# Query/key split moved to VectorE straight from PSUM, and attention-output evacuation regrouped from per pair to per batch element

A Trainium2 kernel in raw Bass, reviewed for correctness before it was run.

## The reference

~~~python
import numpy as np
import jax
import jax.numpy as jnp
def _softmax(x, axis=-1):
    return jax.nn.softmax(x, axis=axis)
def _gelu(x):
    return jax.nn.gelu(x, approximate=True)
def _silu(x):
    return jax.nn.silu(x)
def _sigmoid(x):
    return jax.nn.sigmoid(x)
def _layernorm(x, axis=-1, eps=1e-05):
    m = jnp.mean(x, axis=axis, keepdims=True)
    v = jnp.var(x, axis=axis, keepdims=True)
    return (x - m) / jnp.sqrt(v + eps)
def _scatter_add(tgt, idx, src, axis=0):
    return tgt.at[idx].add(src)
def _segment_sum(src, seg, n):
    return jax.ops.segment_sum(src, seg, n)
kernel_name = 'mk_flamingo_gated_d1_seqx_r8_e848cc'
def setup_inputs(seed: int=0):
    np.random.seed(seed)
    _w = jnp.asarray
    def _rec_inputs():
        import jax
        import jax.numpy as jnp
        _rk = jax.random.key(seed)
        x = 4.136e-05 + 0.9999 * jax.random.normal(jax.random.fold_in(_rk, 1), (32, 128, 128), jnp.float32)
        _lenS = 128 - jax.random.randint(jax.random.fold_in(_rk, 7), (32,), 0, max(1, 128 // 4) + 1, jnp.int32)
        _lenS2 = 128 - jax.random.randint(jax.random.fold_in(_rk, 8), (32,), 0, max(1, 128 // 4) + 1, jnp.int32)
        _ctx_2048P = jax.random.normal(jax.random.fold_in(_rk, 11), (32, 16, 256), jnp.float32)
        _ctx_2048c = jax.random.dirichlet(jax.random.fold_in(_rk, 511), 0.3 * jnp.ones((16,), jnp.float32), (32, 128))
        _ctx_2048t = jnp.einsum('bsk,bkd->bsd', _ctx_2048c, _ctx_2048P)
        _ctx_2048t = _ctx_2048t * jax.lax.rsqrt(jnp.mean(jnp.square(_ctx_2048t)) + 1e-12) * 0.953939
        ctx_2048 = -0.000392918 + 0.999932 * (_ctx_2048t + 0.3 * jax.random.normal(jax.random.fold_in(_rk, 611), (32, 128, 256), jnp.float32))
        itok_Bx1_68_817 = jax.random.randint(jax.random.fold_in(_rk, 12), (32, 1), 68, 818, jnp.int32)
        _g = jax.random.normal(jax.random.fold_in(_rk, 9001), (2, 1), jnp.float32)
        _g = jnp.sign(_g) * jnp.maximum(jnp.abs(_g), 1.0) + (_g == 0) * 1.0
        g_xattn = _g[0]
        g_ffn = _g[1]
        return (x, ctx_2048, itok_Bx1_68_817, g_xattn, g_ffn)
    x, ctx_2048, itok_Bx1_68_817, g_xattn, g_ffn = _rec_inputs()
    def _L0_xattn_setup():
        import jax, jax.numpy as jnp
        import numpy as np
        UNITS = 128
        NUM_HEADS = 16
        MASK_VALUE = -1000000000000.0
        def _split_heads(x, n):
            B, S, D = x.shape
            return x.reshape(B, S, n, D // n).transpose(0, 2, 1, 3)
        key = jax.random.key(seed)
        k1, k2, k3, k4 = jax.random.split(key, 4)
        B, S = (8, 128)
        memory = jax.random.normal(k1, (B, S, 2 * UNITS), dtype=jnp.float32)
        query = jax.random.normal(k2, (B, S, UNITS), dtype=jnp.float32)
        b = jax.random.normal(k3, (S,), dtype=jnp.float32)
        seq_len = jax.random.randint(k4, (B, 1), 0, S, dtype=jnp.int32)
        return {'memory': memory, 'query': query, 'b': b, 'seq_len': seq_len}
    _L0_xattn_all = _L0_xattn_setup()
    _L0_xattn_in = {k: v for k, v in _L0_xattn_all.items() if k in ('b',)}
    del _L0_xattn_all
    def _L0_ffn_setup():
        import jax, jax.numpy as jnp
        import numpy as np
        B, S, D_MODEL, D_FF, E, R, TOP_K = (4, 256, 128, 512, 8, 16, 2)
        key = jax.random.key(seed)
        ks = jax.random.split(key, 9)
        sd = 1.0 / np.sqrt(D_MODEL)
        return {'hidden_states': jax.random.normal(ks[0], (B, S, D_MODEL), jnp.float32), 'wi': jax.random.normal(ks[1], (D_FF, D_MODEL), jnp.float32) * sd, 'bi': jax.random.normal(ks[2], (D_FF,), jnp.float32) * 0.01, 'wo': jax.random.normal(ks[3], (D_MODEL, D_FF), jnp.float32) * (1.0 / np.sqrt(D_FF)), 'bo': jax.random.normal(ks[4], (D_MODEL,), jnp.float32) * 0.01, 'lora_A': jax.random.normal(ks[5], (E, R, D_MODEL), jnp.float32) * sd, 'lora_B': jax.random.normal(ks[6], (E, D_FF, R), jnp.float32) * 0.02, 'gate_w': jax.random.normal(ks[7], (E, D_MODEL), jnp.float32) * sd, 'gate_b': jax.random.normal(ks[8], (E,), jnp.float32) * 0.01}
    _L0_ffn_all = _L0_ffn_setup()
    _L0_ffn_in = {k: v for k, v in _L0_ffn_all.items() if k in ('wi', 'bi', 'wo', 'bo', 'lora_A', 'lora_B', 'gate_w', 'gate_b')}
    del _L0_ffn_all
    return {'x': x, 'ctx_2048': ctx_2048, 'itok_Bx1_68_817': itok_Bx1_68_817, 'g_xattn': g_xattn, 'g_ffn': g_ffn, 'L0_xattn_b': _L0_xattn_in['b'], 'L0_ffn_wi': _L0_ffn_in['wi'], 'L0_ffn_bi': _L0_ffn_in['bi'], 'L0_ffn_wo': _L0_ffn_in['wo'], 'L0_ffn_bo': _L0_ffn_in['bo'], 'L0_ffn_lora_A': _L0_ffn_in['lora_A'], 'L0_ffn_lora_B': _L0_ffn_in['lora_B'], 'L0_ffn_gate_w': _L0_ffn_in['gate_w'], 'L0_ffn_gate_b': _L0_ffn_in['gate_b']}
def reference(x, ctx_2048, itok_Bx1_68_817, g_xattn, g_ffn, L0_xattn_b, L0_ffn_wi, L0_ffn_bi, L0_ffn_wo, L0_ffn_bo, L0_ffn_lora_A, L0_ffn_lora_B, L0_ffn_gate_w, L0_ffn_gate_b):
    import jax
    import jax.numpy as jnp
    def _L0_xattn_ref(memory, query, b, seq_len):
        import jax, jax.numpy as jnp
        import numpy as np
        UNITS = 128
        NUM_HEADS = 16
        MASK_VALUE = -1000000000000.0
        def _split_heads(x, n):
            B, S, D = x.shape
            return x.reshape(B, S, n, D // n).transpose(0, 2, 1, 3)
        B, S, _ = query.shape
        dh = UNITS // NUM_HEADS
        k_mem, v_mem = jnp.split(memory, 2, axis=2)
        Q = _split_heads(query, NUM_HEADS) * dh ** (-0.5)
        Kh = _split_heads(k_mem, NUM_HEADS)
        Vh = _split_heads(v_mem, NUM_HEADS)
        logits = jnp.einsum('bhqd,bhkd->bhqk', Q, Kh) + b
        valid = (jnp.arange(S)[None, :] < seq_len[:, 0:1]).astype(jnp.float32)
        logits = logits + MASK_VALUE * (1.0 - valid)[:, None, None, :]
        weights = jax.nn.softmax(logits, axis=-1)
        out = jnp.einsum('bhqk,bhkd->bhqd', weights, Vh)
        return out.transpose(0, 2, 1, 3).reshape(B, S, UNITS)
    def _L0_ffn_ref(hidden_states, wi, bi, wo, bo, lora_A, lora_B, gate_w, gate_b):
        import jax, jax.numpy as jnp
        import numpy as np
        B, S, D_MODEL, D_FF, E, R, TOP_K = (4, 256, 128, 512, 8, 16, 2)
        logits = jnp.einsum('bsd,ed->bse', hidden_states, gate_w) + gate_b
        scores = jax.nn.softmax(logits, axis=-1)
        top_v, top_i = jax.lax.top_k(scores, TOP_K)
        val_sum = top_v.sum(axis=-1)
        out = jnp.zeros_like(hidden_states)
        for e in range(E):
            count = (top_i == e).sum(axis=-1).astype(hidden_states.dtype)
            gate = count * val_sum
            inter = jnp.einsum('bsd,fd->bsf', hidden_states, wi) + bi + jnp.einsum('bsr,fr->bsf', jnp.einsum('bsd,rd->bsr', hidden_states, lora_A[e]), lora_B[e])
            h = jax.nn.relu(inter)
            expert_out = jnp.einsum('bsf,df->bsd', h, wo) + bo
            out = out + gate[..., None] * expert_out
        return out
    x = x + jnp.tanh(g_xattn[0]) * _L0_xattn_ref(ctx_2048, _layernorm(x, axis=-1), L0_xattn_b, itok_Bx1_68_817)
    x = x + jnp.tanh(g_ffn[0]) * _L0_ffn_ref(_layernorm(x, axis=-1), L0_ffn_wi, L0_ffn_bi, L0_ffn_wo, L0_ffn_bo, L0_ffn_lora_A, L0_ffn_lora_B, L0_ffn_gate_w, L0_ffn_gate_b)
    return x
_drawn_inputs = setup_inputs
def setup_inputs(seed=0):
    import zlib
    import numpy as np
    out = dict(_drawn_inputs(seed))
    spreads = {}
    factors = {'L0_ffn_bi': 8.0, 'L0_ffn_bo': 6.976, 'L0_ffn_gate_b': 8.0}
    for name, (base, spread) in spreads.items():
        noise = np.random.default_rng([zlib.crc32(name.encode()), seed]).standard_normal(out[name].shape)
        drawn = base * np.exp(spread * noise) if base else spread * noise
        out[name] = jnp.asarray(drawn.astype(out[name].dtype))
    for name, factor in factors.items():
        out[name] = (out[name] * factor).astype(out[name].dtype)
    return out
~~~

## The kernel before

This version passed the check below.

Parts that the change does not touch are left out, as marked.

~~~python
from contextlib import ExitStack
import concourse.bass as bass
from concourse import mybir
ALU = mybir.AluOpType
ACT = mybir.ActivationFunctionType
AX = mybir.AxisListType
F32 = mybir.dt.float32
F32R = mybir.dt.float32r
BF16 = mybir.dt.bfloat16
I32 = mybir.dt.int32
MASK = -1.0e12
EPS = 1.0e-5
QPART = [0, 0, 1, 1, 0, 2]
KPART = [0, 1, 0, 1, 2, 0]
STEP = 8
BIAS_ROW = 6
MAX_ROW = 7
PARTS = 3
def flamingo(nc, x, ctx, seq_len, g_xattn, g_ffn, b, wi, bi, wo, bo, lora_a, lora_b, gate_w, gate_b, out):
    B, S, D = x.shape
    H = 16
    DH = D // H
    F = wi.shape[0]
    E, R, _ = lora_a.shape
    FC = F // 128
    PAIRS = B // 2
    QUADS = B // 4
    SLOTS = 4
    HP = H // 2
    ROWS = 2 * DH
    CH = 4
    G = 4
    GT = 4
    GROUPS = B // GT
    UW = E * R + E
    LINES = 2
    NV = 4
    es = ExitStack()
    with es:
        def sb(name, shape, dt):
            return es.enter_context(nc.sbuf_tensor(name, shape, dt))
        def psum(name, shape, dt):
            return es.enter_context(nc.psum_tensor(name, shape, dt))
        def sem(name):
            return es.enter_context(nc.semaphore(name))
        X = sb("X", [128, B, D], F32)
        KV = sb("KV", [128, B, 2 * D], F32)
# ... lines 48 to 65 left out
        pattern = sb("pattern", [B, PARTS * ROWS], BF16)
        stats = sb("stats", [128, B, 6], F32)
        mv = sb("mv", [128, B, 2], F32)
        veps = sb("veps", [128, B], F32)
        rstd = sb("rstd", [128, B], F32)
        qmul = sb("qmul", [128, B], F32)
        qadd = sb("qadd", [128, B], F32)
        xhat = sb("xhat", [128, 2, 2, D], F32)
        kperm = sb("kperm", [128, 2, 2, D], F32)
        full = sb("full", [128, 512], F32)
        rest = sb("rest", [128, 2, 512], F32)
        part = sb("part", [128, 2, 2 * PARTS, 512], BF16)
        negmax = sb("negmax", [128, 2, 2, H], F32)
        max_rest = sb("max_rest", [128, 2, H], F32)
        max_part = sb("max_part", [128, 2, 2, 128], BF16)
        max_rows = sb("max_rows", [128, 2, 256], BF16)
        probs = sb("probs", [128, 4, 512], F32)
        vpad = sb("vpad", [128, NV, CH * 128], F32)
        o_rows = sb("o_rows", [128, 2, 512], F32)
        rsum = sb("rsum", [128, 2 * H], F32)
        wi_in = sb("wi_in", [128, FC, D], F32)
        wo_in = sb("wo_in", [128, FC * 128], F32)
        b_in = sb("b_in", [128, FC, E, R], F32)
        a_in = sb("a_in", [128, D], F32)
        gw_in = sb("gw_in", [E, D], F32)
        wiT = sb("wiT", [128, FC, 128], F32)
        woT = sb("woT", [128, FC, 128], F32)
        bT = sb("bT", [128, FC, 128], F32)
# ... lines 94 to 121 left out
        stack = lent.enter_context(nc.sbuf_tensor("stack", [128, SLOTS, HP, 1024], BF16))
# ... lines 123 to 169 left out
        s_pow = sem("s_pow")
        s_scale = sem("s_scale")
        s_add = sem("s_add")
        s_kperm = sem("s_kperm")
        s_xhat = sem("s_xhat")
        s_kperm0 = sem("s_kperm0")
        s_xhat0 = sem("s_xhat0")
        s_qkT = sem("s_qkT")
        s_t1 = sem("s_t1")
        s_full = sem("s_full")
        s_rest = sem("s_rest")
        s_t2 = sem("s_t2")
        s_t3 = sem("s_t3")
        s_stack = [sem(f"s_stack{i}") for i in range(2 * SLOTS)]
        s_maxrow = [sem(f"s_maxrow{i}") for i in range(4)]
        s_sc1 = sem("s_sc1")
        s_max = sem("s_max")
        s_msplit = sem("s_msplit")
        s_mT = sem("s_mT")
# ... lines 189 to 191 left out
        s_vpad = sem("s_vpad")
        s_pv = sem("s_pv")
        s_oc = sem("s_oc")
        s_oT = sem("s_oT")
        s_norm = sem("s_norm")
# ... lines 197 to 220 left out
        LEAD = 2
        LAG = 5
        FILL = 1024
        WEIGHTS_AT = PAIRS - 3
        BATCHES = [(0, 2), (2, 4), (4, 8), (8, 12)] + [(n, n + 4) for n in range(12, B, 4)]
        NNORM = 2
        NMS = 4
        NST2 = 10
        NGATE = 21
        NFIN = GT
        FILLS = (2, 4, 4, 4)
        ONES = 1.0 + 16256 / 8388608
        BN_AT = []
# ... lines 234 to 238 left out
        def score_rows(u):
            a = 64 * (u // 2)
            return slice(a, a + 64), u % 2
        def pair_part(i, p):
            return part[:, (p // 2) % 2, i:i + PARTS + 1:PARTS, 256 * (p % 2):256 * (p % 2) + 256]
        def transposed(p):
# ... lines 245 to 253 left out
        def products(p, r):
# ... lines 255 to 257 left out
            return dst[:, :, :, c0:c0 + 256], part[:, t, first:first + step + 1:step, c0:c0 + 256]
        def halves(t):
            return t.rearrange("p (s c) -> p s c", s=2)
        def v_window(n, c, g):
# ... lines 262 to 273 left out
        def _(sp):
# ... lines 275 to 279 left out
            def load_v(lo, hi):
                sp.dma_start(KV[:, lo:hi, D:2 * D], ctx_t[:, lo:hi, D:2 * D]).then_inc(s_v[0 if lo == 0 else 1], 16)
            def load_kv(k):
                lo, hi = BATCHES[k]
# ... lines 284 to 289 left out
            def clear_max(Q):
                if Q >= SLOTS:
                    sp.wait_ge(s_sc2, 4 * CH * (Q - SLOTS + 1))
                else:
                    sp.wait_ge(s_ones[Q], FILLS[Q])
# ... lines 295 to 304 left out
            def pair_to_stack(p, i):
                sp.wait_ge((s_t1, s_t2, s_t3)[i], p + 1)
                for r in residues(i)[0:1 if i == 1 and p < LEAD else None]:
                    sp.dma_start(*products(p, r)).then_inc(s_stack[p % len(s_stack)], 16)
# ... lines 309 to 375 left out
        def _(pool):
            pool.memset(half_neg[:, :], -0.5).then_inc(s_half, 1)
            pool.memset(zerosb[:, :].bitcast(F32), 0.0).then_inc(s_zeros, 1)
            pool.memset(slot_words(0)[:, 2048:4096], ONES).then_inc(s_ones[0], 1)
            pool.memset(ident[:, :], 0.0).then_inc(s_ident, 1)
            pool.wait_ge(s_ident, 1)
            pool.affine_select(out=ident[:, :], in_=ident[:, :], compare_op=ALU.not_equal, fill=1.0, base=0,
# ... lines 383 to 404 left out
            def bias_split():
                pool.wait_ge(s_bias, 2)
                pool.tensor_copy(bias_part[:, 0, :], bias_rows[:, :]).then_inc(s_bias, 1)
                pool.wait_ge(s_bias, 3)
                pool.tensor_tensor(bias_rest[:, :], bias_rows[:, :], bias_part[:, 0, :], ALU.subtract).then_inc(s_bias, 1)
                pool.wait_ge(s_bias, 4)
                pool.tensor_copy(bias_part[:, 1, :], bias_rest[:, :]).then_inc(s_bias, 1)
                pool.wait_ge(s_bias, 5)
                pool.tensor_tensor(bias_part[:, 2, :], bias_rest[:, :], bias_part[:, 1, :], ALU.subtract).then_inc(s_bias, 1)
            def power(k):
                lo, hi = BATCHES[k]
# ... lines 416 to 434 left out
            def place_v(n):
                if n < 12:
                    pool.wait_ge(s_v[0 if n < 4 else 1], 16)
                else:
                    pool.wait_ge(s_kv[batch_of(n)], 16)
                if n >= NV:
                    pool.wait_ge(s_pv, CH * (n - NV + 1))
                else:
                    pool.wait_ge(s_vone, CH)
                v = KV[:, n, D:2 * D].rearrange("p (b g c d) -> p b g c d", b=2, g=G, c=2)
                dst = vpad[:, n % NV, :].rearrange("p (b c g w) -> p b g c w", b=2, c=2, g=G)
                for c in range(2):
                    pool.tensor_copy(dst[:, :, :, c, v_column(c):v_column(c) + DH], v[:, :, :, c, :]).then_inc(s_vpad, 1)
            def first_rest(p):
                pool.wait_ge(s_full, p - LEAD + 1)
                pool.wait_ge(s_t2, p - 1)
                pool.wait_ge(s_t3, p - 1)
                pool.tensor_tensor(halves(rest[:, p % 2, :]), halves(full[:, :]), pair_part(0, p),
                                   ALU.subtract).then_inc(s_rest, 1)
            def third_part(p):
                pool.wait_ge(s_t2, p + 1)
                if p == LEAD:
                    pool.wait_ge(s_t3, LEAD)
                pool.tensor_tensor(pair_part(2, p), halves(rest[:, p % 2, :]), pair_part(1, p),
                                   ALU.subtract).then_inc(s_t3, 1)
            def split_max(p):
                src = negmax[:, p % 2, :, :].rearrange("p i (a h) -> p i a h", a=2)
                rest_of = max_rest[:, :, :].rearrange("p i (a h) -> p i a h", a=2)
                parts = max_part[:, p % 2, :, :].rearrange("p i (a t h) -> p i a t h", a=2, h=HP)
                o = NMS * p
                pool.wait_ge(s_max, 2 * CH * (p + 1))
                if p == 0:
                    pool.wait_ge(s_dve_const, 3)
# ... lines 468 to 470 left out
                pool.wait_ge(s_msplit, o + 1)
                pool.tensor_tensor(rest_of, src, parts[:, :, :, 0, :], ALU.subtract).then_inc(s_msplit, 1)
                pool.wait_ge(s_msplit, o + 2)
                pool.tensor_copy(parts[:, :, :, 1, :], rest_of).then_inc(s_msplit, 1)
                pool.wait_ge(s_msplit, o + 3)
                pool.tensor_tensor(parts[:, :, :, 2, :], rest_of, parts[:, :, :, 1, :],
                                   ALU.subtract).then_inc(s_msplit, 1)
            def weight_low(whole, parts, ready):
                pool.wait_ge(s_wTc, ready)
                pool.tensor_tensor(parts[:, 1, :, :], whole[:, :, :], parts[:, 0, :, :], ALU.subtract).then_inc(s_w_lo, 1)
            def rsqrt2(g):
                pool.wait_ge(s_stat2, NST2 * g + 9)
                pool.tensor_tensor(rstd2[:, :], veps2[:, :], half_neg[:, 0:GT], ALU.pow).then_inc(s_pow2, 1)
            def x_low(g):
                pool.wait_ge(s_x_hi, g + 1)
                pool.tensor_tensor(x_part[:, g % 2, 1, :], xT[:, g % 2, :], x_part[:, g % 2, 0, :],
                                   ALU.subtract).then_inc(s_x_lo, 1)
            def make_base(g):
                pool.wait_ge(s_gate, NGATE * (g + 1))
# ... lines 490 to 503 left out
            for k in range(4):
                pool.memset(slot_words(1)[:, FILL * k:FILL * (k + 1)], ONES).then_inc(s_ones[1], 1)
            permute_k(2)
            power(2)
            normalise(2)
            pool.memset(identb[:, :], 0.0).then_inc(s_identb, 1)
            pool.wait_ge(s_identb, 1)
            pool.affine_select(out=identb[:, :], in_=identb[:, :], compare_op=ALU.not_equal, fill=1.0, base=0,
                               pattern=[[-1, 128]], channel_multiplier=1).then_inc(s_identb, 1)
            first_rest(2)
            permute_k(3)
            normalise(3)
            third_part(2)
            pool.memset(bias_line[:, 512 * LINES:].bitcast(F32), 0.0).then_inc(s_blank, 1)
            pool.iota(first[:, :], pattern=[[-1, E]], base=E, channel_multiplier=0,
                      allow_small_or_imprecise_dtypes=True).then_inc(s_first, 1)
            power(3)
            for q in range(PAIRS + 3):
                if 0 <= q - 1 < PAIRS:
                    split_max(q - 1)
                if q + 4 < PAIRS:
                    permute_k(q + 4)
                if q == 0:
                    first_rest(3)
                if q == PAIRS:
                    rsqrt2(0)
                if q == 2:
                    place_v(0)
                if 2 <= q and 2 * q - 3 < B:
                    place_v(2 * q - 3)
                if q + 4 < PAIRS:
                    normalise(q + 4)
                if 0 < q and q + 3 < PAIRS:
                    first_rest(q + 3)
                if 2 <= q and 2 * q - 2 < B:
                    place_v(2 * q - 2)
                if q == PAIRS:
                    rsqrt2(1)
                if 1 < q and q % 2 == 1 and q // 2 + 4 < len(BATCHES):
                    power(q // 2 + 4)
                if q + 3 < PAIRS:
                    third_part(q + 3)
                if q == 1:
# ... lines 547 to 549 left out
                if q == WEIGHTS_AT + 2:
                    weight_low(bT, b_part, 5)
                if q == PAIRS + 1:
                    rsqrt2(2)
                    x_low(0)
# ... lines 555 to 561 left out
        def _(act):
# ... lines 563 to 568 left out
            def share_of_copies(p):
                act.wait_ge(s_t2, p + 1)
                act.wait_ge(s_ones[p // 2], FILLS[p // 2])
                for r in residues(1)[1:]:
                    act.dma_start(*products(p, r)).then_inc(s_stack[p % len(s_stack)], 16)
            def copy_line(Q):
                act.wait_ge(s_lineT, Q + 1)
                act.activation(bias_line[:, 512 * Q:512 * Q + 512], bank[4 + 2 * Q][0:ROWS, :], ACT.Copy).then_inc(s_line, 1)
            def later_lines(i):
                act.wait_ge(s_bias, 6)
# ... lines 579 to 589 left out
            def ones_beside_v():
                act.wait_ge(s_vzero, 1)
                for c in range(CH):
                    at = 128 * c + v_column(c) + DH
                    act.activation(vpad[:, :, at:at + 97:32], half_neg[:, 0:4 * NV].rearrange("p (n g) -> p n g", n=NV),
                                   ACT.Copy, bias=1.0, scale=0.0).then_inc(s_vone, 1)
            def normalise_first(p):
                act.wait_ge(s_add, 1)
# ... lines 598 to 602 left out
            def permute_k(p):
                act.wait_ge(s_kv[p], 16)
                for i in range(2):
                    act.activation(kperm[:, p % 2, i, :].rearrange("p (a d h) -> p a d h", a=2, d=DH),
                                   KV[:, 2 * p + i, 0:D].rearrange("p (a h d) -> p a d h", a=2, d=DH),
                                   ACT.Copy).then_inc(s_kperm0, 1)
            def copy_weights(i):
                dst = (wiT, woT, bT)[i][:, :, :].rearrange("p c f -> p (c f)") if i < 3 else agT[:, :]
                act.wait_ge(s_wT, i + 1)
                act.activation(dst, qk_t[:, 0:dst.shape[1]], ACT.Copy).then_inc(s_wTc, 1)
                if i in (0, 2):
                    hi = (wi_part, None, b_part)[i][:, 0, :, :].rearrange("p c f -> p (c f)")
                    act.activation(hi, qk_t[:, :], ACT.Copy).then_inc(s_wTc, 1)
            def first_part(p):
                act.wait_ge(s_qkT, p + 1)
                if p >= 4:
                    act.wait_ge(s_stack[(p - 4) % len(s_stack)], stack_done(p - 4))
                act.activation(pair_part(0, p), halves(transposed(p)[:, :]), ACT.Copy).then_inc(s_t1, 1)
            def float_copy(p):
                act.wait_ge(s_rest, p)
                act.activation(full[:, :], qk_t[:, :], ACT.Copy).then_inc(s_full, 1)
            def second_part(p):
                act.wait_ge(s_rest, p + 1)
                act.activation(pair_part(1, p), halves(rest[:, p % 2, :]), ACT.Copy).then_inc(s_t2, 1)
            def exps(n, c):
                i = CH * n + c
                act.wait_ge(s_sc2, i + 1)
                if i >= 4:
                    act.wait_ge(s_pv, i - 3)
                act.activation(probs[:, i % 4, :], sc2[i % 2][:, :], ACT.Exp).then_inc(s_exp, 1)
            def copy_o(p):
                act.wait_ge(s_pv, 2 * CH * (p + 1))
                if p >= 2:
                    act.wait_ge(s_oT, p - 1)
                act.activation(o_rows[:, p % 2, :], o_acc[:, :], ACT.Copy).then_inc(s_oc, 1)
            def copy_max(p):
                act.wait_ge(s_mT, p + 1)
                if p >= 2:
                    act.wait_ge(s_maxrow[(p - 2) % 4], 16 * ((p - 2) // 4 + 1))
                act.activation(max_rows[:, p % 2, :], bank_max[:, 0:256], ACT.Copy).then_inc(s_mTc, 1)
            def normalise(g):
                act.wait_ge(s_stat2, NST2 * (g + 1))
                act.wait_ge(s_pow2, g + 1)
                if g >= 1:
# ... lines 647 to 650 left out
            def copy_xT(g):
                act.wait_ge(s_xT, g + 1)
                if g >= 2:
                    act.wait_ge(s_ug, g - 1)
                    act.wait_ge(s_x_lo, g - 1)
                act.activation(xT[:, g % 2, :], qk_t[:, :], ACT.Copy).then_inc(s_xTc, 1)
            def x_high(g):
                act.wait_ge(s_xTc, g + 1)
                if g >= 2:
                    act.wait_ge(s_d, FC * (g - 1))
                act.activation(x_part[:, g % 2, 0, :], xT[:, g % 2, :], ACT.Copy).then_inc(s_x_hi, 1)
            def gate_exp(g):
                act.wait_ge(s_gate, NGATE * g + 4)
                act.activation(lexp[:, :, :], lsh[:, :, :], ACT.Exp).then_inc(s_gexp, 1)
            def copy_uT(g):
                for i, src in enumerate((qk_t, o_t)):
                    act.wait_ge(s_uT, 2 * g + i + 1)
                    if g >= 1:
                        act.wait_ge(s_d, FC * g)
                    act.activation(u_part[:, i, 0, :], src[:, :], ACT.Copy).then_inc(s_uTc, 1)
            def relu(g, c):
                i = FC * g + c
# ... lines 673 to 682 left out
            second_part(0)
            copy_line(0)
            share_of_copies(0)
            first_part(1)
            ones_beside_v()
            second_part(1)
            share_of_copies(1)
            copy_line(1)
            first_part(2)
            float_copy(2)
            ones_in_slot(2, 2)
            second_part(2)
            ones_in_slot(2, 3)
            load_gates()
            later_lines(0)
            for q in range(PAIRS + 3):
                for i in range(2):
                    n = 2 * q + i - LAG
                    for c in range(CH):
                        if 0 <= n < B:
                            exps(n, c)
                        if c == 1 and n % 2 == 0 and 2 <= n <= B:
                            copy_o(n // 2 - 1)
                        if i == 0:
                            if c == 2 and q + 3 < PAIRS:
                                first_part(q + 3)
                            if c == 3 and 0 <= q - 1 < PAIRS:
                                copy_max(q - 1)
                            if c == 3 and q + 3 < PAIRS:
                                float_copy(q + 3)
                        else:
                            if c == 2 and q + 3 < PAIRS:
                                second_part(q + 3)
                        if (q, i, c) == (0, 0, 3):
                            later_lines(1)
                            ones_in_slot(3, 0)
                        if (q, i, c) == (0, 1, 2):
                            later_lines(2)
                            ones_in_slot(3, 1)
# ... lines 722 to 759 left out
                    copy_uT(g + 1)
                if g + 2 < GROUPS:
                    gate_exp(g + 2)
        @block.tensor
        def _(pe):
            pe.wait_ge(s_ident, 2)
            def transpose_weights(k):
                if k == 0:
                    pe.wait_ge(s_w, 16 * 11)
                    pe.wait_ge(s_full, PAIRS - LEAD)
                else:
                    pe.wait_ge(s_wTc, (2, 3, 5, 6)[k - 1])
                if k == 3:
                    pe.transpose(qk_t[:, 0:128], a_in[:, :], ident[:, :])
                    mm = pe.transpose(qk_t[:, 128:UW], gw_in[:, :], ident[0:E, 0:E])
                elif k == 4:
                    pe.wait_ge(s_shift, 2)
                    for c in range(FC):
                        mm = pe.matmul(qk_t[:, 0:D], bi_wide[:, c, :], woT[:, c, :], start=(c == 0), stop=(c == FC - 1))
                else:
                    for c in range(FC):
                        src = (wi_in[:, c, :], wo_in[:, c * 128:(c + 1) * 128],
                               b_in[:, c, :, :].rearrange("p e r -> p (e r)"))[k]
                        mm = pe.transpose(qk_t[:, c * 128:(c + 1) * 128], src, ident[:, :])
                mm.then_inc(s_wT, 1)
            def transpose_k(p):
                if p < LEAD:
                    pe.wait_ge(s_kperm0, 2 * (p + 1))
                else:
                    pe.wait_ge(s_kperm, 2 * (p - LEAD + 1))
                    if p == LEAD:
                        pe.wait_ge(s_rest, 1)
                    else:
                        pe.wait_ge(s_full, p - LEAD)
                for i in range(2):
                    pe.transpose(transposed(p)[:, 256 + i * 128:256 + (i + 1) * 128], kperm[:, p % 2, i, :], ident[:, :])
            def transpose_q(p):
                if p < LEAD:
                    pe.wait_ge(s_xhat0, 2 * (p + 1))
                else:
                    pe.wait_ge(s_xhat, 2 * (p - LEAD + 1))
                for i in range(2):
                    mm = pe.transpose(transposed(p)[:, i * 128:(i + 1) * 128], xhat[:, p % 2, i, :], ident[:, :])
                mm.then_inc(s_qkT, 1)
            def place_bias(Q):
                if Q == 0:
                    pe.wait_ge(s_bias, 6)
                    pe.wait_ge(s_place, 3)
                for j in range(4):
                    for i in range(PARTS):
                        mm = pe.matmul(bank[4 + 2 * Q][0:ROWS, j * 128:(j + 1) * 128],
                                       place[:, 4 * Q + j, i * ROWS:(i + 1) * ROWS], bias_part[:, i, :],
                                       start=(i == 0), stop=(i == PARTS - 1))
                mm.then_inc(s_lineT, 1)
            def scores(m, n, c):
                first, second = 0 <= m < B, 0 <= n < B
# ... lines 816 to 821 left out
                if second:
# ... lines 823 to 825 left out
                    if k == 0:
                        pe.wait_ge(s_rest, LEAD)
                    if k >= 2:
                        pe.wait_ge(s_exp, k - 1)
                for j in range(G):
                    if first:
# ... lines 832 to 834 left out
                        if j == G - 1:
                            mm.then_inc(s_sc1, 1)
                    if second:
                        (at, h0), q0, t = score_rows(UNITS2[c]), (n % 4) * 128, (n // 4) % SLOTS
                        mm = pe.matmul(sc2[k % 2][:, j * 128:(j + 1) * 128], stack[at, t, h0 + 2 * j, 512 + q0:640 + q0],
                                       stack[at, t, h0 + 2 * j, q0:q0 + 128], start=True, stop=True)
                        if j == G - 1:
                            mm.then_inc(s_sc2, 1)
            def transpose_max(p):
                pe.wait_ge(s_msplit, NMS * (p + 1))
                if p == 0:
                    pe.wait_ge(s_identb, 2)
                else:
                    pe.wait_ge(s_mTc, p)
                for i in range(2):
                    mm = pe.transpose(bank_max[:, i * 128:(i + 1) * 128], max_part[:, p % 2, i, :], identb[:, :])
                mm.then_inc(s_mT, 1)
            def weigh_v(n, c):
                i = CH * n + c
                if c == 0:
                    pe.wait_ge(s_vpad, 2 * (n + 1))
                    if n == 0:
                        pe.wait_ge(s_line, LINES)
                    elif n % 2 == 0:
                        pe.wait_ge(s_oc, n // 2)
                pe.wait_ge(s_exp, i + 1)
                c0 = 256 * (n % 2) + 128 * (c // 2)
                for j in range(G):
                    mm = pe.matmul(o_acc[32 * j:32 * j + 32, c0:c0 + 128], v_window(n, UNITS2[c], j),
                                   probs[:, i % 4, j * 128:(j + 1) * 128], start=(c % 2 == 0),
                                   stop=(c % 2 == 1))
                mm.then_inc(s_pv, 1)
            def transpose_o(p):
                pe.wait_ge(s_oc, p + 1)
                if p >= 1:
                    pe.wait_ge(s_norm, NNORM * p)
                for i in range(4):
                    mm = pe.transpose(o_t[:, i * 128:(i + 1) * 128], o_rows[:, p % 2, i * 128:(i + 1) * 128], ident[:, :])
                mm.then_inc(s_oT, 1)
            def transpose_x(g):
                pe.wait_ge(s_xh2, GT * (g + 1))
                if g == 0:
                    pe.wait_ge(s_shift, 3)
                elif g == 1:
                    pe.wait_ge(s_xTc, 1)
                elif g >= 2:
                    pe.wait_ge(s_u_lo, 2 * g - 3)
                for t in range(GT):
                    mm = pe.transpose(qk_t[:, t * 128:(t + 1) * 128], xhat2[:, t, :], ident[:, :])
                mm.then_inc(s_xT, 1)
            def lora_and_gates(g):
                pe.wait_ge(s_xTc, g + 1)
                if g >= 1:
                    pe.wait_ge(s_u, 4 * g)
                else:
                    pe.wait_ge(s_max, CH * B)
                for t in range(GT):
                    c0 = (t % 2) * UW
                    mm = pe.matmul(ug_bank(t)[:, c0:c0 + UW], xT[:, g % 2, t * 128:(t + 1) * 128], agT[:, :],
                                   start=True, stop=True)
                mm.then_inc(s_ug, 1)
            def transpose_u(g):
                for i, dst in enumerate((qk_t, o_t)):
# ... lines 898 to 902 left out
                    else:
                        pe.wait_ge(s_norm, NNORM * PAIRS)
                    for t in range(GT):
                        mm = pe.transpose(dst[:, t * 128:(t + 1) * 128],
                                          u[:, i, t, :, :].rearrange("p e r -> p (e r)"), ident[:, :])
                    mm.then_inc(s_uT, 1)
            def three(dst, w, v, start, stop, closed=False):
                for k, (a, b) in enumerate(((0, 0), (0, 1), (1, 0))):
# ... lines 911 to 932 left out
            def out_weights(g):
# ... lines 934 to 936 left out
                for t in range(GT):
                    for c in range(FC):
                        mm = pe.matmul(bank_out[:, t * 128:(t + 1) * 128], hsum[:, c, t * 128:(t + 1) * 128], woT[:, c, :],
                                       start=(c == 0), stop=(c == FC - 1))
                mm.then_inc(s_o, 1)
            def behind(j):
                if 0 <= j < CH * B:
# ... lines 944 to 952 left out
            for q in range(PAIRS + 3):
                for i in range(2):
                    m, n = 2 * q + i, 2 * q + i - LAG
                    for c in range(CH):
                        if c == 3:
                            behind(CH * n)
                        scores(m, n, c)
                        if i == 0 and q + 3 < PAIRS:
                            if c == 0:
                                transpose_k(q + 3)
                            if c == 2:
                                transpose_q(q + 3)
                        if c == 3 and n % 2 == 0 and 2 <= n <= B:
                            transpose_o(n // 2 - 1)
                        if c != 2:
                            behind(CH * n + c - 2)
                        if i == 0 and c == 2 and 0 <= q - 1 < PAIRS:
                            transpose_max(q - 1)
                        if c == 2 and 0 <= 2 * (q - WEIGHTS_AT) + i < 5:
                            transpose_weights(2 * (q - WEIGHTS_AT) + i)
                        at = (q - PAIRS, i, c)
                        if at == (0, 1, 1):
                            transpose_x(0)
# ... lines 976 to 999 left out
        def _(dve):
# ... lines 1001 to 1027 left out
            def normalise(p):
                dve.wait_ge(s_scale, p + 1)
                for i in range(2):
                    n = 2 * p + i
                    dve.tensor_scalar(xhat[:, p % 2, i, :].rearrange("p (a d h) -> p a d h", a=2, d=DH),
                                      X[:, n, :].rearrange("p (a h d) -> p a d h", a=2, d=DH),
                                      mv[:, n, 0:1], qmul[:, n:n + 1], ALU.subtract, ALU.mult).then_inc(s_xhat0, 1)
            def first_rest(p):
                dve.wait_ge(s_t1, p + 1)
                dve.tensor_tensor(halves(rest[:, p % 2, :]), halves(transposed(p)[:, :]), pair_part(0, p),
                                  ALU.subtract).then_inc(s_rest, 1)
            def third_part(p):
                dve.wait_ge(s_t2, p + 1)
                dve.tensor_tensor(pair_part(2, p), halves(rest[:, p % 2, :]), pair_part(1, p),
                                  ALU.subtract).then_inc(s_t3, 1)
            dve.memset(slot_words(0)[:, 0:2048], ONES).then_inc(s_ones[0], 1)
            moments_of(0)
            dve.wait_ge(s_col, 16)
            dve.tensor_copy(seq_colf[:, :], seq_col[:, :]).then_inc(s_dve_const, 1)
# ... lines 1047 to 1053 left out
            dve.memset(max_part[:, :, :, :], 0.0).then_inc(s_dve_const, 1)
            first_rest(0)
            for n in range(4, 6):
                stats_of(n)
            third_part(0)
            for n in range(6, 8):
                stats_of(n)
            for n in range(4, 8):
                aggregate(n)
            variances(2)
            first_rest(1)
            scale(2)
            third_part(1)
            for k in range(2):
                dve.memset(slot_words(2)[:, FILL * k:FILL * (k + 1)], ONES).then_inc(s_ones[2], 1)
            def row_max(n, c):
                i, p = CH * n + c, n // 2
                dve.wait_ge(s_sc1, i + 1)
                if n % 2 == 0 and c == 0 and p >= 2:
                    dve.wait_ge(s_msplit, NMS * (p - 2) + 2)
                u = UNITS1[c]
                dve.tensor_reduce(negmax[:, p % 2, n % 2, 8 * (u // 2) + u % 2:8 * (u // 2) + u % 2 + 7:2], bank_cols(sc1[i % 2]), AX.X, ALU.max,
                                  negate=True).then_inc(s_max, 1)
            def add_attention(p, step):
                heads = o_t[:, :].rearrange("p (i u w) -> p i u w", i=2, w=2 * DH)
                if step == 0:
                    dve.wait_ge(s_oT, p + 1)
                    dve.reciprocal(rsum[:, :], o_t[:, :].rearrange("p (u w) -> p u w", w=2 * DH)[:, :, DH]).then_inc(s_norm, 1)
                else:
                    if p == 0:
                        dve.wait_ge(s_tanh, 1)
                    dve.wait_ge(s_norm, NNORM * p + 1)
                    dve.scalar_tensor_tensor(
                        out=KV[:, 2 * p:2 * p + 2, 0:D].rearrange("p i (u d) -> p i u d", d=DH), in0=heads[:, :, :, 0:DH],
                        scalar=tanh_g[:, 0:1],
                        in1=rsum[:, :].rearrange("p (i u) -> p i u", i=2)[:, :, :, None].to_broadcast([128, 2, H, DH]),
                        op0=ALU.mult, op1=ALU.mult).then_inc(s_norm, 1)
            def residual(g):
                dve.wait_ge(s_norm, NNORM * 2 * (g + 1))
                dve.tensor_tensor(X[:, GT * g:GT * (g + 1), :], X[:, GT * g:GT * (g + 1), :],
                                  KV[:, GT * g:GT * (g + 1), 0:D], ALU.add).then_inc(s_xadd, 1)
# ... lines 1095 to 1184 left out
            def u_low(g):
                for k, src in enumerate((qk_t, o_t)):
                    dve.wait_ge(s_uTc, 2 * g + k + 1)
                    dve.tensor_tensor(u_part[:, k, 1, :], src[:, :], u_part[:, k, 0, :],
                                      ALU.subtract).then_inc(s_u_lo, 1)
            def finish(g):
                dve.wait_ge(s_base, g + 1)
# ... lines 1192 to 1195 left out
                    dve.scalar_tensor_tensor(out=res[:, g % 2, t, :], in0=bank_out[:, t * 128:(t + 1) * 128],
                                             scalar=gate[:, g % 2, t:t + 1], in1=base[:, t, :], op0=ALU.mult,
                                             op1=ALU.add).then_inc(s_fin, 1)
            for q in range(PAIRS + 4):
                for i in range(2):
                    m, n = 2 * q + i, 2 * q + i - LAG
                    for c in range(CH):
                        if 0 <= m < B:
                            row_max(m, c)
                        if (i, c) in ((0, 1), (0, 2)) and 0 <= q - 4 < PAIRS:
                            add_attention(q - 4, c - 1)
                        if (q, i, c) == (0, 0, 0):
                            for k in range(*BATCHES[3]):
                                stats_of(k)
                        if (q, i, c) == (0, 0, 2):
                            for k in range(*BATCHES[3]):
                                aggregate(k)
                            variances(3)
                        if (q, i, c) == (0, 1, 0):
                            scale(3)
                        later = 12 + 2 * q + (i if q % 2 == 0 else c - 1)
                        if q == 1:
                            later = 12 + c
                        if q >= 1 and later < B and (c == 2 if q % 2 == 0 else i == 1 if q == 1 else i == 0 and c in (1, 2)):
                            stats_of(later)
                            aggregate(later)
# ... lines 1222 to 1296 left out
_INS = ["x", "ctx_2048", "itok_Bx1_68_817", "g_xattn", "g_ffn", "L0_xattn_b", "L0_ffn_wi", "L0_ffn_bi", "L0_ffn_wo",
        "L0_ffn_bo", "L0_ffn_lora_A", "L0_ffn_lora_B", "L0_ffn_gate_w", "L0_ffn_gate_b"]
def kernel(**inputs):
# ... lines 1300 to 1305 left out
    for name in _INS:
        a = _np.ascontiguousarray(inputs[name])
        arrays[f"in_{name}_dram"] = a
        args.append(nc.dram_tensor(f"in_{name}_dram", a.shape, _mybir.dt.from_np(a.dtype), kind="ExternalInput").ap())
    shape = inputs["x"].shape
    args.append(nc.dram_tensor("out_0_dram", shape, _mybir.dt.float32, kind="ExternalOutput").ap())
# ... lines 1312 to 1315 left out
~~~

## The change

The change drops the fp32 staging copy `full`. VectorE now forms the first remainder of every pair directly from the transposed PSUM tile, which frees ScalarE of `float_copy` and GpSimd of `first_rest`. Attention output leaves `o_acc` one batch element at a time, through four 256-column `o_rows` slots, so evacuation and the back-transpose start earlier. Semaphore counts for `s_oc` and `s_oT` are rescaled to match.

~~~diff
--- before.py
+++ after.py
@@ -71,18 +71,17 @@
         qmul = sb("qmul", [128, B], F32)
         qadd = sb("qadd", [128, B], F32)
         xhat = sb("xhat", [128, 2, 2, D], F32)
         kperm = sb("kperm", [128, 2, 2, D], F32)
-        full = sb("full", [128, 512], F32)
         rest = sb("rest", [128, 2, 512], F32)
         part = sb("part", [128, 2, 2 * PARTS, 512], BF16)
         negmax = sb("negmax", [128, 2, 2, H], F32)
         max_rest = sb("max_rest", [128, 2, H], F32)
         max_part = sb("max_part", [128, 2, 2, 128], BF16)
         max_rows = sb("max_rows", [128, 2, 256], BF16)
         probs = sb("probs", [128, 4, 512], F32)
         vpad = sb("vpad", [128, NV, CH * 128], F32)
-        o_rows = sb("o_rows", [128, 2, 512], F32)
+        o_rows = sb("o_rows", [128, 4, 256], F32)
         rsum = sb("rsum", [128, 2 * H], F32)
         wi_in = sb("wi_in", [128, FC, D], F32)
         wo_in = sb("wo_in", [128, FC * 128], F32)
         b_in = sb("b_in", [128, FC, E, R], F32)
@@ -175,9 +174,8 @@
         s_kperm0 = sem("s_kperm0")
         s_xhat0 = sem("s_xhat0")
         s_qkT = sem("s_qkT")
         s_t1 = sem("s_t1")
-        s_full = sem("s_full")
         s_rest = sem("s_rest")
         s_t2 = sem("s_t2")
         s_t3 = sem("s_t3")
         s_stack = [sem(f"s_stack{i}") for i in range(2 * SLOTS)]
@@ -444,14 +442,8 @@
                 v = KV[:, n, D:2 * D].rearrange("p (b g c d) -> p b g c d", b=2, g=G, c=2)
                 dst = vpad[:, n % NV, :].rearrange("p (b c g w) -> p b g c w", b=2, c=2, g=G)
                 for c in range(2):
                     pool.tensor_copy(dst[:, :, :, c, v_column(c):v_column(c) + DH], v[:, :, :, c, :]).then_inc(s_vpad, 1)
-            def first_rest(p):
-                pool.wait_ge(s_full, p - LEAD + 1)
-                pool.wait_ge(s_t2, p - 1)
-                pool.wait_ge(s_t3, p - 1)
-                pool.tensor_tensor(halves(rest[:, p % 2, :]), halves(full[:, :]), pair_part(0, p),
-                                   ALU.subtract).then_inc(s_rest, 1)
             def third_part(p):
                 pool.wait_ge(s_t2, p + 1)
                 if p == LEAD:
                     pool.wait_ge(s_t3, LEAD)
@@ -509,9 +501,8 @@
             pool.memset(identb[:, :], 0.0).then_inc(s_identb, 1)
             pool.wait_ge(s_identb, 1)
             pool.affine_select(out=identb[:, :], in_=identb[:, :], compare_op=ALU.not_equal, fill=1.0, base=0,
                                pattern=[[-1, 128]], channel_multiplier=1).then_inc(s_identb, 1)
-            first_rest(2)
             permute_k(3)
             normalise(3)
             third_part(2)
             pool.memset(bias_line[:, 512 * LINES:].bitcast(F32), 0.0).then_inc(s_blank, 1)
@@ -522,20 +513,16 @@
                 if 0 <= q - 1 < PAIRS:
                     split_max(q - 1)
                 if q + 4 < PAIRS:
                     permute_k(q + 4)
-                if q == 0:
-                    first_rest(3)
                 if q == PAIRS:
                     rsqrt2(0)
                 if q == 2:
                     place_v(0)
                 if 2 <= q and 2 * q - 3 < B:
                     place_v(2 * q - 3)
                 if q + 4 < PAIRS:
                     normalise(q + 4)
-                if 0 < q and q + 3 < PAIRS:
-                    first_rest(q + 3)
                 if 2 <= q and 2 * q - 2 < B:
                     place_v(2 * q - 2)
                 if q == PAIRS:
                     rsqrt2(1)
@@ -617,11 +604,8 @@
                 act.wait_ge(s_qkT, p + 1)
                 if p >= 4:
                     act.wait_ge(s_stack[(p - 4) % len(s_stack)], stack_done(p - 4))
                 act.activation(pair_part(0, p), halves(transposed(p)[:, :]), ACT.Copy).then_inc(s_t1, 1)
-            def float_copy(p):
-                act.wait_ge(s_rest, p)
-                act.activation(full[:, :], qk_t[:, :], ACT.Copy).then_inc(s_full, 1)
             def second_part(p):
                 act.wait_ge(s_rest, p + 1)
                 act.activation(pair_part(1, p), halves(rest[:, p % 2, :]), ACT.Copy).then_inc(s_t2, 1)
             def exps(n, c):
@@ -629,13 +613,13 @@
                 act.wait_ge(s_sc2, i + 1)
                 if i >= 4:
                     act.wait_ge(s_pv, i - 3)
                 act.activation(probs[:, i % 4, :], sc2[i % 2][:, :], ACT.Exp).then_inc(s_exp, 1)
-            def copy_o(p):
-                act.wait_ge(s_pv, 2 * CH * (p + 1))
-                if p >= 2:
-                    act.wait_ge(s_oT, p - 1)
-                act.activation(o_rows[:, p % 2, :], o_acc[:, :], ACT.Copy).then_inc(s_oc, 1)
+            def copy_o(n):
+                act.wait_ge(s_pv, CH * (n + 1))
+                if n >= 4:
+                    act.wait_ge(s_oT, n - 3)
+                act.activation(o_rows[:, n % 4, :], o_acc[:, 256 * (n % 2):256 * (n % 2) + 256], ACT.Copy).then_inc(s_oc, 1)
             def copy_max(p):
                 act.wait_ge(s_mT, p + 1)
                 if p >= 2:
                     act.wait_ge(s_maxrow[(p - 2) % 4], 16 * ((p - 2) // 4 + 1))
@@ -688,9 +672,8 @@
             second_part(1)
             share_of_copies(1)
             copy_line(1)
             first_part(2)
-            float_copy(2)
             ones_in_slot(2, 2)
             second_part(2)
             ones_in_slot(2, 3)
             load_gates()
@@ -700,17 +683,15 @@
                     n = 2 * q + i - LAG
                     for c in range(CH):
                         if 0 <= n < B:
                             exps(n, c)
-                        if c == 1 and n % 2 == 0 and 2 <= n <= B:
-                            copy_o(n // 2 - 1)
+                        if c == 1 and 0 <= n - 1 < B:
+                            copy_o(n - 1)
                         if i == 0:
                             if c == 2 and q + 3 < PAIRS:
                                 first_part(q + 3)
                             if c == 3 and 0 <= q - 1 < PAIRS:
                                 copy_max(q - 1)
-                            if c == 3 and q + 3 < PAIRS:
-                                float_copy(q + 3)
                         else:
                             if c == 2 and q + 3 < PAIRS:
                                 second_part(q + 3)
                         if (q, i, c) == (0, 0, 3):
@@ -765,9 +746,9 @@
             pe.wait_ge(s_ident, 2)
             def transpose_weights(k):
                 if k == 0:
                     pe.wait_ge(s_w, 16 * 11)
-                    pe.wait_ge(s_full, PAIRS - LEAD)
+                    pe.wait_ge(s_rest, PAIRS)
                 else:
                     pe.wait_ge(s_wTc, (2, 3, 5, 6)[k - 1])
                 if k == 3:
                     pe.transpose(qk_t[:, 0:128], a_in[:, :], ident[:, :])
@@ -786,12 +767,9 @@
                 if p < LEAD:
                     pe.wait_ge(s_kperm0, 2 * (p + 1))
                 else:
                     pe.wait_ge(s_kperm, 2 * (p - LEAD + 1))
-                    if p == LEAD:
-                        pe.wait_ge(s_rest, 1)
-                    else:
-                        pe.wait_ge(s_full, p - LEAD)
+                    pe.wait_ge(s_rest, 1 if p == LEAD else p)
                 for i in range(2):
                     pe.transpose(transposed(p)[:, 256 + i * 128:256 + (i + 1) * 128], kperm[:, p % 2, i, :], ident[:, :])
             def transpose_q(p):
                 if p < LEAD:
@@ -854,23 +832,24 @@
                 if c == 0:
                     pe.wait_ge(s_vpad, 2 * (n + 1))
                     if n == 0:
                         pe.wait_ge(s_line, LINES)
-                    elif n % 2 == 0:
-                        pe.wait_ge(s_oc, n // 2)
+                    elif n >= 2:
+                        pe.wait_ge(s_oc, n - 1)
                 pe.wait_ge(s_exp, i + 1)
                 c0 = 256 * (n % 2) + 128 * (c // 2)
                 for j in range(G):
                     mm = pe.matmul(o_acc[32 * j:32 * j + 32, c0:c0 + 128], v_window(n, UNITS2[c], j),
                                    probs[:, i % 4, j * 128:(j + 1) * 128], start=(c % 2 == 0),
                                    stop=(c % 2 == 1))
                 mm.then_inc(s_pv, 1)
-            def transpose_o(p):
-                pe.wait_ge(s_oc, p + 1)
-                if p >= 1:
-                    pe.wait_ge(s_norm, NNORM * p)
-                for i in range(4):
-                    mm = pe.transpose(o_t[:, i * 128:(i + 1) * 128], o_rows[:, p % 2, i * 128:(i + 1) * 128], ident[:, :])
+            def transpose_o(n):
+                pe.wait_ge(s_oc, n + 1)
+                if n >= 2 and n % 2 == 0:
+                    pe.wait_ge(s_norm, NNORM * (n // 2))
+                for i in range(2):
+                    at = 256 * (n % 2) + 128 * i
+                    mm = pe.transpose(o_t[:, at:at + 128], o_rows[:, n % 4, i * 128:(i + 1) * 128], ident[:, :])
                 mm.then_inc(s_oT, 1)
             def transpose_x(g):
                 pe.wait_ge(s_xh2, GT * (g + 1))
                 if g == 0:
@@ -961,10 +940,10 @@
                             if c == 0:
                                 transpose_k(q + 3)
                             if c == 2:
                                 transpose_q(q + 3)
-                        if c == 3 and n % 2 == 0 and 2 <= n <= B:
-                            transpose_o(n // 2 - 1)
+                        if c == 3 and 0 <= n - 1 < B:
+                            transpose_o(n - 1)
                         if c != 2:
                             behind(CH * n + c - 2)
                         if i == 0 and c == 2 and 0 <= q - 1 < PAIRS:
                             transpose_max(q - 1)
@@ -1033,8 +1012,10 @@
                                       X[:, n, :].rearrange("p (a h d) -> p a d h", a=2, d=DH),
                                       mv[:, n, 0:1], qmul[:, n:n + 1], ALU.subtract, ALU.mult).then_inc(s_xhat0, 1)
             def first_rest(p):
                 dve.wait_ge(s_t1, p + 1)
+                if p >= 2:
+                    dve.wait_ge(s_t3, p - 1)
                 dve.tensor_tensor(halves(rest[:, p % 2, :]), halves(transposed(p)[:, :]), pair_part(0, p),
                                   ALU.subtract).then_inc(s_rest, 1)
             def third_part(p):
                 dve.wait_ge(s_t2, p + 1)
@@ -1063,8 +1044,9 @@
             variances(2)
             first_rest(1)
             scale(2)
             third_part(1)
+            first_rest(2)
             for k in range(2):
                 dve.memset(slot_words(2)[:, FILL * k:FILL * (k + 1)], ONES).then_inc(s_ones[2], 1)
             def row_max(n, c):
                 i, p = CH * n + c, n // 2
@@ -1076,9 +1058,9 @@
                                   negate=True).then_inc(s_max, 1)
             def add_attention(p, step):
                 heads = o_t[:, :].rearrange("p (i u w) -> p i u w", i=2, w=2 * DH)
                 if step == 0:
-                    dve.wait_ge(s_oT, p + 1)
+                    dve.wait_ge(s_oT, 2 * (p + 1))
                     dve.reciprocal(rsum[:, :], o_t[:, :].rearrange("p (u w) -> p u w", w=2 * DH)[:, :, DH]).then_inc(s_norm, 1)
                 else:
                     if p == 0:
                         dve.wait_ge(s_tanh, 1)
@@ -1201,8 +1183,10 @@
                     m, n = 2 * q + i, 2 * q + i - LAG
                     for c in range(CH):
                         if 0 <= m < B:
                             row_max(m, c)
+                        if (i, c) == (0, 3) and q + 3 < PAIRS:
+                            first_rest(q + 3)
                         if (i, c) in ((0, 1), (0, 2)) and 0 <= q - 4 < PAIRS:
                             add_attention(q - 4, c - 1)
                         if (q, i, c) == (0, 0, 0):
                             for k in range(*BATCHES[3]):
~~~

## The check

The check is the build for the chip, then a run in the instruction-level simulator with its race detector on. The run must end, and the outputs must be finite and agree with the reference within bounds. The ways it can end:

A. it passes
B. a data race: two accesses to the same memory (SBUF, PSUM or DRAM) that nothing orders, a PSUM bank conflict among them
C. a semaphore race: a wait that different increments can meet, or an increment or clear that is not ordered with a wait and can change what the wait sees
D. deadlock or hang: instructions wait on each other for ever, whether the build finds the cycle, the simulator stops, or the run times out
E. NaN or inf turns up in an output or on the way
F. wrong values: finite, but they differ from the reference by more than the check allows
G. a read of memory that was never written or still holds another tile's data, or an access out of bounds
H. the build refuses the kernel: no space, an operand or instruction that the hardware rules do not allow, or a check of the builder such as low-precision accumulation
I. the chip stops the program with an error

## The review, before the run

**`rest` and `part`.** DVE `first_rest(p)` overwrites `rest[:, p % 2, :]`, which `second_part(p-2)` and `third_part(p-2)` read. The new `dve.wait_ge(s_t3, p - 1)` covers `third_part(p-2)`. That instruction itself waits `s_t2 >= p-1`, so the ACT read is covered too. `third_part(2)` on Pool still waits `s_t3 >= LEAD`, so the `s_t3` count has one order. Reuse of `pair_part` after four pairs is held by `s_stack`, which follows all three parts. Safe.

**`qk_t`.** ACT reads it in `first_part`, then DVE after `s_t1`, then PE rewrites it after `pe.wait_ge(s_rest, 1 if p == LEAD else p)`. For p=3 the wait is 3, meaning `first_rest(2)` is done. `s_rest` is incremented for pairs 0, 1 and 2 in the prologue and 3..15 in the loop. That makes 16, so `transpose_weights(0)` waiting for `PAIRS` is exact. The readers never overlap a writer.

**Deadlock.** `first_rest(q+3)` follows `row_max(2q, 3)`. That already needs PE past `transpose_q(q+3)`, which PE issues at c=2. ACT reaches `first_part(q+3)` at (q,0,2) needing PE work only up to there. `transpose_k(q+3)` needs `first_rest(q+2)` from trip q-1. `scale(3)` comes after `first_rest(3)`, but pair 3 belongs to batch 2, already scaled. `transpose_o(2p)` at (p+3,0,3) needs `add_attention(p-1)`, which DVE issues at c=1 and c=2 of the same q. No cycle found.

**`o_rows` and `o_t`.** `copy_o(n)` reuses slot n%4 after `s_oT >= n-3`, which is `transpose_o(n-4)`. `add_attention(p)` waits `s_oT >= 2(p+1)`. Even `transpose_o(n)` waits `s_norm >= NNORM*(n//2)`, and the odd one follows it on PE before DVE reads. The last one, n-1=31, runs at q=18, i=1. Column placement equals the old four-block layout. Safe.

**`o_acc`, the place that deserves the least trust.** It is 512 fp32 columns, exactly one 2 KiB bank, with both halves in the same four quadrants. Previously the whole bank was handed over: ACT copied it after both elements were finished, and the next even `weigh_v` waited for that copy.

Now `copy_o(n-1)` runs after `s_pv >= CH*n`, reading half (n-1)%2. PE issues `weigh_v(n, 0)` at c=3, writing half n%2 of the same bank. Its wait is `pe.wait_ge(s_oc, n - 1)`, which means only `copy_o(n-2)` has finished. For n=1 there is no `s_oc` wait at all.

The byte ranges are disjoint, but the bank is shared. The Trainium skill's PSUM page says TensorE writing while ScalarE reads one bank and quadrant collides even at disjoint columns.

Could another wait order them? `weigh_v(n, 0)` needs `s_exp >= 4n+1`, that is `exps(n, 0)`. `scores(.., n, 2)` also needs `exps(n, 0)`. ACT runs `copy_o(n-1)` after `exps(n, 1)`, one instruction later than either wait. The first wait that includes it is `pe.wait_ge(s_oc, n + 1)` inside `transpose_o(n-1)`, which is n at that call. That sits after `behind(CH * n)` in the c=3 step. The visible waits on `s_mTc`, `s_msplit` and `s_xhat` lead back to earlier work.

Concretely at n=2, `copy_o(1)` reads columns 256..511 while `weigh_v(2, 0)` writes columns 0..127, needing only `s_oc >= 1`. Timing does not separate them either. In the tail, where m >= B, only four bf16 score matmuls lie between `weigh_v(n-1, 3)` and `weigh_v(n, 0)`. The 256-column ACT copy lasts a few hundred nanoseconds.

**Numerics and build.** The subtraction reads the same fp32 values from PSUM that `full` held. The DVE form, with one PSUM input and one bf16 SBUF input, was already used for pairs 0 and 1. SBUF use shrinks.

**Remaining doubt.** The check may see only overlapping bytes and let the shared bank through. Hidden Pool waits in `permute_k` could also have leaned on the removed `first_rest`, though `permute_k(2)` already ran without it.

Chances: A 0.26, B 0.62, C 0.02, D 0.04, E 0.01, F 0.02, G 0.01, H 0.01, I 0.01.

Forecast: B

## The result

The version failed with a data race.

~~~text
PsumBankConflict: PSUM bank conflict (core 0): Activation READ(bank4) and the earlier PE WRITE(bank4) both use PSUM bank 4, partitions 0-31, and nothing orders them: the earlier instruction is PE instruction #211 and engine Activation is only synchronized with PE instructions through #198. Two engines may not access one 2048-byte PSUM bank within the same 32-partition quadrant at the same time, reads included and whether or not their bytes overlap (here partitions 0-31 on PE and 0-127 on Activation): the bank is one single-ported RAM per partition and the hardware does not arbitrate. On trn2 the NEFF runs to completion and NRT reports TRAINIUM_NC_ERROR_TYPE_PSUM_COLLISION (NRT_EXEC_COMPLETED_WITH_ERR, code 1004), a colliding read can return corrupted data and a colliding Activation or DVE write is mostly dropped; measured for every pairing of a PE write, an Activation read or write and a DVE read or write in one block, clean across quadrants and across banks. Order the two with a semaphore wait, or put them on different banks. (neuron-cc's scheduler fences such pairs, in a pass concourse does not run; Tile serializes the accesses to each PSUM bank.)
Prior Instruction I-2053 :  PE Matmult wait:S[s_exp]>=5 out=[dt.float32@bank4_set+256:[[512, 32], [1, 128]]] in=[dt.float32@probs_set:[[2048, 128], [1, 128]], dt.float32@vpad_set+512:[[2048, 128], [1, 32]]] start_tensor_calc=True stop_tensor_calc=False tile_size=(128, 32) tile_position=(0, 0) 
Current Instruction I-951 : ACT Activation wait:S[s_pv]>=4 out=[dt.float32@o_rows_set:[[1024, 128], [1, 256]]] in=[dt.float32@bank4_set:[[512, 128], [1, 256]], 0, 1, 0] func=ActivationFunctionType.Copy  update:S[s_oc]++1
~~~

## The repair

A later version passed the same check. Against the failing version:

~~~diff
--- before.py
+++ after.py
@@ -827,20 +827,20 @@
                 for i in range(2):
                     mm = pe.transpose(bank_max[:, i * 128:(i + 1) * 128], max_part[:, p % 2, i, :], identb[:, :])
                 mm.then_inc(s_mT, 1)
             def weigh_v(n, c):
                 i = CH * n + c
                 if c == 0:
                     pe.wait_ge(s_vpad, 2 * (n + 1))
                     if n == 0:
                         pe.wait_ge(s_line, LINES)
-                    elif n >= 2:
-                        pe.wait_ge(s_oc, n - 1)
+                    else:
+                        pe.wait_ge(s_oc, n)
                 pe.wait_ge(s_exp, i + 1)
                 c0 = 256 * (n % 2) + 128 * (c // 2)
                 for j in range(G):
                     mm = pe.matmul(o_acc[32 * j:32 * j + 32, c0:c0 + 128], v_window(n, UNITS2[c], j),
                                    probs[:, i % 4, j * 128:(j + 1) * 128], start=(c % 2 == 0),
                                    stop=(c % 2 == 1))
                 mm.then_inc(s_pv, 1)
             def transpose_o(n):
                 pe.wait_ge(s_oc, n + 1)
~~~

## Why

The fault is a hand-over of one PSUM bank that became finer on the reader's side than the bank itself. `o_acc` is 512 fp32 columns, one 2 KiB bank. Before the change ACT copied all of it once per pair, after `s_pv` showed both elements finished. The next even `weigh_v` then waited for that copy.

The change made the reader `copy_o(n)`, which copies 256 columns per element. It let the writer run ahead with:

`elif n >= 2:` / `pe.wait_ge(s_oc, n - 1)`

That wait covers `copy_o(n-2)`, the last reader of the same half. `copy_o(n-1)` reads the other half of the same bank and is not covered. At n=1 there is no `s_oc` wait at all.

The tool's two instructions can be named from their operands.

- The PE matmul waits `s_exp>=5`, so i + 1 = 5 and i = 4 = CH·1 + 0. It writes at `bank4_set+256` and reads `vpad_set+512`, slot 1. It is `weigh_v(1, 0)`, j=0.
- The ACT copy waits `s_pv>=4` = CH·(0+1) and writes the start of `o_rows_set`. It is `copy_o(0)`, reading columns 0 to 255.

Both fall in trip q=3, i=0, where n = 6 − 5 = 1. On PE, `weigh_v(0, 3)` is `behind(3)` at c=1 and raises `s_pv` to 4. At c=2 come `scores(6, 1, 2)`, `transpose_q(6)` and `transpose_max(2)`. At c=3 comes `behind(4)`, which is `weigh_v(1, 0)`. With four first and four second score matmuls, two query transposes and two max transposes, twelve instructions lie between. That fits the message: ACT is synchronised through #198 and the conflict is at #211. Part of `scores` and of `behind` is left out, so the count is a fit and not a proof.

The wait printed on that matmul does not help. `s_exp>=5` is met by `exps(1, 0)`, and ACT issues `copy_o(0)` only after `exps(1, 1)`. Nothing orders the two, so the detector objects although the columns are disjoint.

The repair replaces the branch with `else:` / `pe.wait_ge(s_oc, n)`. Now `weigh_v(n, 0)` waits for `copy_o(n-1)`. That copy in turn waits `s_pv` ≥ CH·n, so it follows `weigh_v(n-1, 3)`. Writer and reader strictly alternate on the bank, for every n from 1 to 31. This is a real order and a cure. No cycle shows in the printed code: `copy_o(n-1)` follows `exps(n, 1)`, whose scores PE issues at c=1, and waits for `weigh_v(n-1, 3)`, also at c=1, and from n=5 on for `transpose_o(n-5)`, issued earlier still. The passing run agrees.

The repair alters only this wait. The removal of `full`, the move of `first_rest` to VectorE, the four `o_rows` slots and the new `s_oT` counts are in both the failing and the passing version. They have nothing to do with the failure.

The price is that PE may no longer write one half while ACT reads the other. Putting the halves on two banks would keep that overlap (not run; the printed code does not show that a bank is free).

The run stopped at its first conflict. Later elements lack the same order by the code, but no run shows them failing. Whether the output values would have been wrong is also not shown.

## On a chip

Yes, it can do harm on a chip. The Trainium skill's PSUM page reports that a TensorE write and a ScalarE read in one bank and quadrant collide even at disjoint columns, with status 1004, and that colliding reads mostly return wrong data. The tool message names the same status and says that the read can return corrupted data. Whether the two accesses would coincide in time in this kernel is not shown.

## The review in hindsight

The review was right, in letter and in place. The deciding step was to treat the bank, not the byte range, as the thing to be ordered: "The byte ranges are disjoint, but the bank is shared." It then tested the other candidate wait, `s_exp`, and found that it falls short, because it is met by `exps(n, 0)` and `copy_o(n-1)` is issued after `exps(n, 1)`. It also wrote "For n=1 there is no `s_oc` wait at all", which is exactly the reported pair, although its worked example was n=2.

One supporting sentence was too broad: "In the tail, where m >= B, only four bf16 score matmuls lie between `weigh_v(n-1, 3)` and `weigh_v(n, 0)`." At q=16, i=0, c=2 the printed loop also issues `transpose_max(15)`. At q=16, i=1, c=1 it issues `transpose_x(0)` after `behind`. Other lines of that loop are left out. The forecast did not depend on it: the missing order was already established, and the conflict came at q=3, not in the tail.

## What to carry to other kernels

When a change splits the evacuation of a PSUM tile into pieces, check that the writer's wait still covers every read of the bank, not only the reads of the columns it is about to overwrite. Accesses by two engines to disjoint columns of one bank and quadrant still conflict when nothing orders them. Work out which copy each semaphore value stands for, and look at the first trips, where a guarded wait may be skipped altogether. Overlapping a write by one engine with a read by another in PSUM needs two banks (or different quadrants); within one bank and quadrant the accesses must be ordered.
